# A change to a kernel

A Trainium2 kernel in raw Bass. Each change is traced through the code before it is run; then its result is given, and at the end why.

## The inputs

The reference program's inputs, by name, type and shape:

~~~text
x: float32 [3125, 128]
src: int32 [103125]
dst: int32 [103125]
edge_attr_32: float32 [103125, 32]
L0_gnn_Wq: float32 [256, 128]
L0_gnn_bq: float32 [256]
L0_gnn_Wk: float32 [256, 128]
L0_gnn_bk: float32 [256]
L0_gnn_Wv: float32 [256, 128]
L0_gnn_bv: float32 [256]
L0_gnn_We: float32 [256, 32]
L0_gnn_Wskip: float32 [128, 128]
L0_gnn_bskip: float32 [128]
L0_gnn_ln1_g: float32 [128]
L0_gnn_ln1_b: float32 [128]
L0_gnn_W1: float32 [256, 128]
L0_gnn_b1: float32 [256]
L0_gnn_W2: float32 [128, 256]
L0_gnn_b2: float32 [128]
L0_gnn_ln2_g: float32 [128]
L0_gnn_ln2_b: float32 [128]
L1_gnn_W0: float32 [128, 256]
L1_gnn_as0: float32 [4, 64]
L1_gnn_ad0: float32 [4, 64]
L1_gnn_b0: float32 [256]
L1_gnn_W1: float32 [256, 256]
L1_gnn_as1: float32 [4, 64]
L1_gnn_ad1: float32 [4, 64]
L1_gnn_b1: float32 [256]
L1_gnn_W2: float32 [256, 128]
L1_gnn_as2: float32 [4, 32]
L1_gnn_ad2: float32 [4, 32]
L1_gnn_b2: float32 [128]
L2_gnn_base_w_src: float32 [128, 128]
L2_gnn_spline_w_src: float32 [128, 128, 11]
L2_gnn_base_w_dst: float32 [128, 128]
L2_gnn_spline_w_dst: float32 [128, 128, 11]
L2_gnn_double_attn: float32 [1, 4, 32]
L2_gnn_bias: float32 [128]
L2_gnn_prelu_a: float32 []
L3_gnn_Wq: float32 [4, 128, 32]
L3_gnn_Wk: float32 [4, 128, 32]
L3_gnn_Wv: float32 [4, 128, 32]
~~~

## The kernel

This version passes the check below. Parts that the changes do not touch are left out, as marked.

~~~python
from contextlib import ExitStack
import numpy as np
import concourse.bass as bass
from concourse import mybir
F32 = mybir.dt.float32
I32 = mybir.dt.int32
BF16 = mybir.dt.bfloat16
ALU = mybir.AluOpType
ACT = mybir.ActivationFunctionType
X = mybir.AxisListType.X
P = 128
N = 3125
E = 103125
# ... lines 14 to 18 left out
NG = NB // G
NEG = -1e30
LOW = -1e38
NEG_SLOPE = 0.2
GE = 2 * P
CT = 24
GC = CT // 2
NGR = (E + NB * (GE - 1)) // GE
SIZES = [GC] * 34 + [7, 6, 6]
NCH = len(SIZES)
# ... lines 29 to 36 stand in the diff
OWN_AT = NCH % RING * CT
SLOTS = RING * GC
HALO = GE + 2
EPAIRS = E + 1 + GE + 2
ROW = CT + 2
assert BASE[NCH] == NGR and QN >= -(-NGR // RG) * RG and SHORT == list(range(FULL, NCH)) and SIZES == sorted(SIZES)[::-1]
assert NB % G == 0
class Ctx:
    def __init__(self, nc):
# ... lines 46 to 49 left out
    def sb(self, name, shape, dt=F32, stack=None):
        return (stack or self.keep).enter_context(self.nc.sbuf_tensor(name, shape, dt))
    def dram(self, name, shape, dt=F32):
        return self.nc.dram_tensor(name, shape, dt, kind="Internal").ap()
# ... lines 54 to 64 left out
    def sb(self, name, shape, dt=F32):
        return self.stack.enter_context(self.nc.sbuf_tensor(f"{self.name}_{name}", shape, dt))
# ... lines 67 to 76 left out
class Chain:
    def __init__(self, eng, sem, steps=None):
        self.eng, self.sem, self.steps, self.k, self.base, self.first = eng, sem, steps, 0, 0, steps is None
        self.fixed = steps is not None
# ... lines 81 to 103 left out
def behind(eng, sem, value):
    if not (isinstance(value, int) and value <= 0):
        eng.wait_ge(sem, value)
def bcast(ap, shape, axis):
    return ap.unsqueeze(axis).to_broadcast(shape)
def prepare(c, T, x_in, heads_in, dst_rows, pairs, W, table):
    nc = c.nc
    ph = Phase(c, "prep")
# ... lines 112 to 121 left out
    before = ph.sb("before", [NB, 1])
# ... lines 123 to 129 left out
    S = ph.sb("S", [P, NB + 1])
# ... lines 131 to 162 left out
    with nc.Block() as block:
        @block.gpsimd
        def _(g):
            g.iota(i_col[:], [[P, 1]], base=0, channel_multiplier=1).then_inc(s("iotas"), 1)
            g.iota(i_blk[:], [[P, 1]], base=0, channel_multiplier=P).then_inc(s("iotas"), 1)
            g.iota(i_row[:], [[1, P]], base=0, channel_multiplier=0).then_inc(s("iotas"), 1)
            g.iota(i_grp[:], [[P, QK]], base=0, channel_multiplier=1).then_inc(s("iotas"), 1)
# ... lines 170 to 184 left out
        def _(sp):
# ... lines 186 to 194 left out
            rows = d_pen.rearrange("(k q u) e -> u q k e", k=QK, u=2)
            for u in range(2):
                sp.dma_start(rows[u], penf[:, :, u * P:u * P + P + 1]).then_inc(s("pen_out"), 16)
# ... lines 198 to 201 left out
            for h in range(4):
                sp.dma_start(T.pen[h * ROW:h * ROW + CT, 0:FULL, :],
                             d_pen[0:FULL * CT, :].rearrange("(c t) e -> t c e", t=CT)).then_inc(s("pen_in"), 16)
                for k in SHORT:
                    sp.dma_start(T.pen[h * ROW:h * ROW + 2 * SIZES[k], k, :],
                                 d_pen[2 * BASE[k]:2 * BASE[k + 1], :]).then_inc(s("pen_in"), 16)
# ... lines 208 to 214 left out
        def _(pe):
# ... lines 216 to 232 left out
            pe.matmul(pt[:, 5, 0:NCH], T.ones[:], firsts[:, 0, :], start=True, stop=True).then_inc(s("firsts_ps"), 1)
            pe.wait_ge(s("firsts"), 2)
            pe.matmul(pt[:, 6, 0:NCH], T.ones[:], firsts[:, 1, :], start=True, stop=True).then_inc(s("firsts_ps"), 1)
# ... lines 236 to 238 left out
        def _(v):
# ... lines 240 to 288 left out
            v.nop(nofuse=True).then_inc(s("meta"), 1)
# ... lines 290 to 299 left out
            v.tensor_copy(srcf[:], gp[:, :, 1:GE + 1, 0]).then_inc(s("srcf"), 1)
            ch.link(v.tensor_tensor(newf[:], dstf[:, :, 1:GE + 2], dstf[:, :, 0:GE + 1], ALU.not_equal))
            v.tensor_scalar(penf[:], newf[:], LOW, None, ALU.mult).then_inc(s("penf"), 1)
            v.tensor_scalar(later, newf[:, :, 0:GE], 0.0, NEG, ALU.is_equal, ALU.mult).then_inc(s("later"), 1)
# ... lines 304 to 308 left out
            for n, tab in enumerate((T.rel, T.src, T.flag)):
# ... lines 310 to 314 left out
            for k in SHORT:
                v.tensor_copy(firsts[:, 0, k:k + 1], T.rel[0:1, 2 * BASE[k]:2 * BASE[k] + 1])
            v.tensor_copy(firsts[:, 0, 0:FULL], T.rel[0:1, 0:FULL * CT].rearrange("p (c t) -> p c t", t=CT)[:, :, 0]
# ... lines 318 to 321 left out
            for k in SHORT:
                v.tensor_copy(firsts[:, 1, k:k + 1], meta_row[:, BASE[k]:BASE[k] + 1, 0])
            v.tensor_copy(firsts[:, 1, 0:FULL], meta_row[:, 0:BASE[FULL], 0].rearrange("p (c g) -> p c g", g=GC)[:, :, 0]
                          ).then_inc(s("firsts"), 1)
            for d in range(2):
                at = 1 - d
                whole = meta_row[:, 0:BASE[FULL], 2 + 2 * d:4 + 2 * d].rearrange("p (c g) o -> p c g o", g=GC)
                v.tensor_copy(T.pent[:, 0:FULL, d, at:CT + at].rearrange("p c (g u) -> p c g u", u=2), whole)
                for k in SHORT:
                    n = 2 * SIZES[k]
                    v.tensor_copy(T.pent[:, k, d, at:n + at].rearrange("p (g u) -> p g u", u=2),
                                  meta_row[:, BASE[k]:BASE[k + 1], 2 + 2 * d:4 + 2 * d])
                    v.memset(T.pent[:, k, d, n + at:CT + at], 0.0)
            v.wait_ge(s("firsts_ps"), 2)
            v.tensor_copy(T.first[:], pt[:, 6, 0:NCH])
            v.tensor_scalar(T.chosen[:], pt[:, 5, 0:NCH], T.pid[:], None, ALU.is_equal).then_inc(s("chosen"), 1)
# ... lines 338 to 342 left out
                node_in.scalar(a, i)
            a.wait_ge(s("h_out"), 16 * NG)
    ph.close()
def message_pass(c, T, name, kind, H, C, W, F, table, nd, acc, attr=None, att=None, ring=None, own_to=None):
    nc = c.nc
    ph = Phase(c, name)
    s = ph.sem
    gat, conv, dot, gatv2 = [kind == k for k in ("gat", "conv", "dot", "gatv2")]
# ... lines 351 to 361 stand in the diff
    shrink = ph.sb("shrink", [P, H])
# ... lines 363 to 370 stand in the diff
        inval = ph.sb("inval", [P, CT])
        top1 = ph.sb("top1", [P, 1])
        most = ph.sb("most", [1, 4])
        delta = ph.sb("delta", [1, 2])
    else:
        low = ph.sb("low", [P, HT])
        shrink_log = ph.sb("shrink_log", [P, H])
        fwd, bwd, whole = [ph.sb(n, [HT, P]) for n in ("fwd", "bwd", "whole")]
# ... lines 379 to 387 left out
    if gat:
# ... lines 389 to 392 left out
        low_own = ph.sb("low_own", [P, HT])
    if not gatv2:
        p_sb = ph.sb("p_sb", [P, RING, HT])
    if dot:
        spare = T.flag[:]
        prod = spare[:, 0:4 * P].rearrange("p (b u f) -> p b u f", b=2, u=2)
        raw = spare[:, 4 * P:4 * P + HT]
    if conv:
# ... lines 401 to 406 stand in the diff
    with nc.Block() as block:
        @block.gpsimd
        def _(gp):
            for ch in range(NCH):
                r = ch % RING
                gp.wait_ge(s("ix"), ch + 1)
                for g in range(SIZES[ch]):
                    if ch >= RING:
                        gp.wait_ge(s("scat"), BASE[ch - RING] + g + 1)
                    gp.nop(nofuse=True)
                    for u in range(2):
                        t = 2 * g + u
                        width = P if conv else W
                        gp.indirect_dma_start(out=ring[:, r, t, 0:width], out_offset=None, in_=table[:, :],
                                              in_offset=bass.IndirectOffsetOnAxis(ap=ixb[:, r, t:t + 1], axis=0)
                                              ).then_inc(s(f"got{r * GC + g}"), 16)
        @block.sync
        def _(sp):
            def landed(ch):
                for g in range(SIZES[ch]):
# ... lines 427 to 433 stand in the diff
            def attributes(ch, r, g):
                n = BASE[ch] + g
                first = sp.value_load(T.e0[0:1, bass.ds(n, 1)], min_val=0, max_val=E)
                if ch >= RING:
                    sp.wait_ge(s("scat"), BASE[ch - RING] + g + 1)
# ... lines 439 to 457 stand in the diff
                for i in range(NG):
                    sp.wait_ge(s("scat"), BASE[NCH - RING + ((i + 1) * G - 1) // CT + 1])
                    own_rows(i, kept[:, OWN_AT:])
# ... lines 461 to 468 stand in the diff
        @block.vector
        def _(v):
# ... lines 471 to 480 stand in the diff
                    v.wait_ge(s(f"got{r * GC + g}"), 32 * use + 32)
                    v.wait_ge(s(f"attr_in{r * GC + g}"), 16 * use + 16)
                    behind(v, s("logits"), 2 * n)
                    for u in range(2):
                        t = 2 * g + u
                        v.wait_ge(s("ex"), 2 * n + u + 1)
                        for h in range(H):
                            last = v.scalar_tensor_tensor(junk[:, u, h, :], ring[:, r, t, :], 1.0,
                                                          ex_ps[:, 2 * (n % 2) + u, h * W:(h + 1) * W], ALU.mult, ALU.mult,
                                                          accum_out=lg[:, r, h * ROW + t:h * ROW + t + 1])
                        last.then_inc(s("logits"), 1)
                if dot:
                    val = prod[:, n % 2]
                    if at == 0:
                        v.wait_ge(s(f"got{r * GC + g}"), 32 * use + 32)
                        v.wait_ge(s("ex"), n + 1)
                        behind(v, s("logits"), n - 1)
                        v.nop(nofuse=True)
                        v.tensor_tensor(val, ring[:, r, 2 * g:2 * g + 2, 0:P],
                                        ex_ps[:, n % EXB, 0:2 * P].rearrange("p (u f) -> p u f", u=2), ALU.mult
                                        ).then_inc(s("prod"), 1)
                    if at == 1:
                        if g == 0:
                            behind(v, s("by_v"), i)
# ... lines 505 to 507 left out
                if gatv2:
                    val = z[:, n % 2].rearrange("p u (h c) -> p u h c", h=H)
                    if at == 0:
                        v.wait_ge(s(f"got{r * GC + g}"), 32 * use + 32)
                        v.wait_ge(s("ex"), n + 1)
                        behind(v, s("logits"), n - 1)
                        v.nop(nofuse=True)
                        v.tensor_tensor(z[:, n % 2], ring[:, r, 2 * g:2 * g + 2, :],
                                        ex_ps[:, n % EXB, 0:2 * F].rearrange("p (u f) -> p u f", u=2), ALU.add
                                        ).then_inc(s("z"), 1)
                    if at == 1:
# ... lines 519 to 522 left out
                    if at == 2:
                        if g == 0:
                            behind(v, s("by_v"), i)
# ... lines 526 to 528 left out
            def messages(i, r, g):
                if conv:
                    return
                if g == 0:
                    v.wait_ge(s("p"), (2 if gat else 1) * (i + 1))
                rows = ring[:, r, 2 * g:2 * g + 2, :]
                if gatv2:
                    rows = rows.rearrange("p u (h c) -> p u h c", h=H)
# ... lines 537 to 543 left out
            def add(i, g):
                m = BASE[i] + g
                block_of = v.value_load(T.blk[0:1, bass.ds(m, 1)], min_val=0, max_val=NB - 1)
                v.wait_ge(s("scat"), m + 1)
                v.nop(nofuse=True)
                v.wait_ge(s("added"), m + SCB)
                here = acc[:, bass.ds(block_of, 1), :].rearrange("p o f -> p (o f)")
                v.tensor_tensor(here, here, sc_ps[:, m % SCB, 0:F], ALU.add).then_inc(s("added"), 1)
            def shrink_sums(ch):
# ... lines 553 to 555 left out
                v.wait_ge(s("added"), BASE[ch] + SCB)
# ... lines 557 to 559 left out
                else:
                    here = acc[:, bass.ds(block_of, 1), :].rearrange("p o (h c) -> p (o h) c", h=H)
                    v.tensor_tensor(here, here, bcast(shrink[:], [P, H, F // H], 2), ALU.mult).then_inc(s("shrunk"), 1)
                v.wait_ge(s("shrunk"), ch + 1)
            def node_maxima(ch, r, at):
# ... lines 565 to 567 left out
                if at == -1:
                    mc.begin(ch)
                    if ct < CT:
                        for of in [leaky[:], own[:]] if gat else []:
                            v.memset(by_head(of)[:, :, ct:CT], LOW)
                        v.memset(by_head(lg[:, r if conv else 0, :])[:, :, ct:CT], LOW).then_inc(s("short"), 1)
                        v.wait_ge(s("short"), ch - FULL + 1)
                    if gat:
                        v.wait_ge(s("chunk_in"), ch + 1)
                        v.wait_ge(s("ex"), BASE[ch + 1])
# ... lines 578 to 593 left out
                    if dot:
                        v.wait_ge(s("logits"), BASE[ch + 1])
# ... lines 596 to 620 left out
                if at == 7:
                    v.wait_ge(s("whole_T"), ch + 1)
                    v.nop(nofuse=True)
                    maxima = mx_ps[:, WHOLE:WHOLE + HT]
                    if gat:
# ... lines 626 to 629 left out
                if at == 9:
                    v.wait_ge(s("delta_all"), ch + 1)
                    v.nop(nofuse=True)
                    coming = lg[0:1, (r + 1) % RING if conv else 0, :]
                    v.tensor_copy(by_head(coming)[:, :, CT + 1], by_head(runs[:, 0, 0:HT])[:, :, CT])
                    v.tensor_scalar(shrink_log[:], mx_ps[:, DELTA:DELTA + H], 0.0, T.chosen[:, bass.ds(ch, 1)],
                                    ALU.min, ALU.mult).then_inc(s("shrink_log"), 1)
            def all_maximum(ch, at):
                if at == -1:
                    mc.begin(ch)
                    ct = 2 * SIZES[ch]
                    mc.link(v.tensor_scalar(inval[:, 0:ct], T.rel[:, bass.ds(2 * BASE[ch], ct)], P - 0.5, NEG,
                                            ALU.is_gt, ALU.mult))
                    v.wait_ge(s("logits"), BASE[ch + 1])
                    behind(v, s("p"), ch)
                    v.nop(nofuse=True)
# ... lines 646 to 649 left out
                if at == 1:
# ... lines 651 to 656 left out
                if at == 3:
                    v.wait_ge(s("delta_all"), ch + 1)
                    v.nop(nofuse=True)
                    v.tensor_copy(T.level[:, ch, :], mx_ps[:, P:P + 2]).then_inc(s("low"), 1)
            def step(i, r, use, reads, maxima, sums_, before):
                part = lambda at: all_maximum(i - 1, at) if gatv2 else node_maxima(i - 1, (r - 1) % RING, at)
                read = SIZES[i] if reads else 0
                summed = SIZES[i - 2] if sums_ else 0
                if conv and sums_:
                    one_hot(i - 2, 0)
                if maxima:
                    part(-1)
# ... lines 669 to 674 stand in the diff
                        messages(i - 2, (r + 1) % RING, g)
                    if g < read:
                        logits(i, r, g, use, 1)
                    if g < 2 and before:
                        add(i - 3, SIZES[i - 3] - 2 + g)
                    if 2 <= g < summed:
                        add(i - 2, g - 2)
                    if g < read:
# ... lines 683 to 685 left out
                    if g == 1 and sums_:
                        shrink_sums(i - 2)
            if gat:
# ... lines 689 to 692 left out
            v.memset(acc, 0.0).then_inc(s("added"), SCB)
            if conv:
# ... lines 695 to 699 left out
            v.wait_ge(s("blank"), 1)
            steps(v, step)
            add(NCH - 1, SIZES[NCH - 1] - 2)
            add(NCH - 1, SIZES[NCH - 1] - 1)
            v.wait_ge(s("added"), NGR + SCB)
        @block.tensor
        def _(pe):
            def expand(i, r, g, use):
# ... lines 708 to 744 stand in the diff
                    if conv:
                        pe.wait_ge(s("logits"), 2 * BASE[ch + 1])
                        if ch >= FULL:
                            pe.wait_ge(s("short"), ch - FULL + 1)
                    else:
                        pe.wait_ge(s("by_v"), ch + 1)
                    behind(pe, s("shrink_log"), ch)
                    pe.nop(nofuse=True)
                    pe.transpose(mx_ps[0:HT, V_T:V_T + P], lg[:, r if conv else 0, :], T.ident[:]).then_inc(s("v_T"), 1)
                if at == 2:
                    pe.wait_ge(s("ends"), 2 * ch + 2)
                    pe.nop(nofuse=True)
                    pe.transpose(row_of(0), fwd[:, P - 1:P], T.turn[0:HT, 0:HT])
                    pe.transpose(row_of(1), bwd[:, 0:1], T.ident[0:HT, 0:HT]).then_inc(s("rows_T"), 1)
                if at == 4:
                    pe.wait_ge(s("runs"), 2 * ch + 2)
                    pe.nop(nofuse=True)
# ... lines 762 to 764 left out
                if at == 6:
                    pe.wait_ge(s("whole"), ch + 1)
                    pe.nop(nofuse=True)
                    pe.transpose(mx_ps[:, WHOLE:WHOLE + HT], whole[:], T.ident[0:HT, 0:HT]).then_inc(s("whole_T"), 1)
                if at == 8:
                    pe.wait_ge(s("delta"), ch + 1)
                    pe.nop(nofuse=True)
                    pe.matmul(mx_ps[:, DELTA:DELTA + H], T.ones[:], delta[:], start=True, stop=True
                              ).then_inc(s("delta_all"), 1)
            def all_maximum(ch, at):
                if at == 0:
                    pe.wait_ge(s("by_v"), ch + 1)
                    pe.nop(nofuse=True)
                    pe.transpose(mx_ps[0:1, 0:P], top1[:], T.ident[:]).then_inc(s("v_T"), 1)
                if at == 2:
                    pe.wait_ge(s("delta"), ch + 1)
                    pe.nop(nofuse=True)
                    pe.matmul(mx_ps[:, P:P + 2], T.ones[:], delta[:], start=True, stop=True).then_inc(s("delta_all"), 1)
            def step(i, r, use, reads, maxima, sums_, before):
                read = SIZES[i] if reads else 0
                summed = SIZES[i - 2] if sums_ else 0
                if reads and not gat:
                    expand(i, r, 0, use)
                for g in range(GC):
                    if gat and 0 < g < read:
                        expand(i, r, g, use)
                    if not gat and g + 1 < read:
                        expand(i, r, g + 1, use)
                    if maxima:
                        if gatv2:
                            all_maximum(i - 1, g)
                        else:
                            node_maxima(i - 1, (r - 1) % RING, g)
                    if g < summed:
                        scatter(i - 2, (r + 1) % RING, g)
                    if gat and g == 0 and read:
                        expand(i, r, 0, use)
            steps(pe, step)
        @block.scalar
        def _(a):
            def turned_one_hot(i, g):
# ... lines 806 to 836 stand in the diff
                    a.wait_ge(s("p"), i + 1)
                behind(a, s("scat"), m - 1)
                a.nop(nofuse=True)
                for u in range(2):
                    t = 2 * g + u
                    for h in range(H):
                        last = a.activation(msgs[:, m % 2, u, h * W:(h + 1) * W], ring[:, r, t, :], ACT.Copy,
                                            scale=p_sb[:, r, h * ROW + t:h * ROW + t + 1])
                last.then_inc(s("msg"), 1)
            def indices(ch, r):
                a.copy(ixb[:, r, 0:2 * SIZES[ch]], T.src[:, bass.ds(2 * BASE[ch], 2 * SIZES[ch])]).then_inc(s("ix"), 1)
            def tile_passes(ch):
                a.copy(pen[:], T.pen[0:HT, bass.ds(ch, 1), :].rearrange("p o e -> p (o e)")).then_inc(s("passes"), 1)
                a.copy(passes[:].rearrange("p d (h t) -> p d h t", h=H),
                       T.pent[:, bass.ds(ch, 1), :, :].rearrange("p o d t -> p (o d) t").unsqueeze(2)
                       .to_broadcast([1, 2, H, ROW])).then_inc(s("passes"), 1)
            def weights(ch, r):
                ct = 2 * SIZES[ch]
                if gat:
                    a.wait_ge(s("low"), 2 * ch + 1)
                    a.nop(nofuse=True)
# ... lines 858 to 862 left out
                a.nop(nofuse=True)
                if gatv2:
                    a.activation(ring[:, r, 0:ct, :].rearrange("p t (h c) -> p t h c", h=H)[:, :, :, C],
                                 lg[:, 0, 0:H * ct].rearrange("p (t h) -> p t h", h=H), ACT.Exp,
                                 bias=T.level[:, ch, 0:1]).then_inc(s("p"), 1)
# ... lines 868 to 870 left out
                if ch + RING < NCH:
                    indices(ch + RING, r)
                if not gatv2:
                    tile_passes(ch + 1)
            def shrinks(ch):
                a.wait_ge(s("shrink_log"), ch + 1)
                a.nop(nofuse=True)
                a.activation(shrink[:], shrink_log[:], ACT.Exp).then_inc(s("shrink"), 1)
            def step(i, r, use, reads, maxima, sums_, before):
# ... lines 880 to 886 stand in the diff
                        weights(i - 1, (r - 1) % RING)
                    if maxima and g == 11 and not gatv2:
                        shrinks(i - 1)
            for r in range(RING):
                indices(r, r)
            if not gatv2:
                tile_passes(0)
            steps(a, step)
    ph.close()
LN_EPS = 1e-5
class Dense:
    def __init__(self, c, T, name, acc=None, ph=None, pt=None):
        self.c, self.T, self.nc = c, T, c.nc
        self.ph = ph or Phase(c, name)
        self.s, self.sb = self.ph.sem, self.ph.sb
        self.pt = self.ph.ps("pt", [P, 8, 512]) if pt is None else pt
# ... lines 903 to 907 left out
    def group(self, ap, i):
        return ap[:, bass.ds(i * G, G)]
    def hT_slot(self, j):
        return self.pt[:, 5 + j // 4, (j % 4) * P:(j % 4) * P + P]
    def norm_vector(self, v, ch, i, src, out, tag, relu=False, gain=None, shift=None):
# ... lines 913 to 916 left out
        v.nop(nofuse=True)
# ... lines 918 to 921 left out
        if gain is None:
# ... lines 923 to 928 left out
        for j in range(G):
            rstd = small[:, 2, j:j + 1]
            if gain is None:
# ... lines 932 to 943 left out
        self.T, self.W, self.s, self.pt, self.table = T, W, ph.sem, pt, table
        sb = ph.sb
# ... lines 946 to 1017 left out
def node_after_conv(c, T, W, acc, table):
    H, C, HC = 2, 160, 256
    ph = Phase(c, "conv_out")
    s, sb = ph.sem, ph.sb
# ... lines 1022 to 1041 left out
    rows = sb("rows", [P, G, 4, 66])
# ... lines 1043 to 1047 left out
    with c.nc.Block() as block:
# ... lines 1049 to 1058 left out
        def _(sp):
# ... lines 1060 to 1064 left out
            for i in range(NG):
                sp.wait_ge(s("rows"), i + 1)
                sp.dma_start(rows_of(table, i), rows[:].rearrange("p g h c -> p g (h c)")).then_inc(s("rows_out"), 16)
            sp.wait_ge(s("rows_out"), 16 * NG)
        @block.vector
        def _(v):
            ch = Chain(v, s("dve"))
            ch.begin(0)
            def attention(i):
                mine = acc[:, blocks(i)]
# ... lines 1075 to 1106 left out
            def last_norms(i):
# ... lines 1108 to 1119 left out
                v.nop(nofuse=True).then_inc(s("x1"), 1)
# ... lines 1121 to 1126 left out
            v.memset(att[:, :, 66], 1.0).then_inc(s("one"), 1)
            v.wait_ge(s("one"), 1)
# ... lines 1129 to 1212 left out
        def _(a):
# ... lines 1214 to 1221 left out
            def next_h(i):
                a.wait_ge(s("shift3"), i + 1)
                for j in range(G):
                    last = a.activation(h[:, j, :], T.xs[:, i * G + j, :], ACT.Relu, bias=shift3[:, j:j + 1],
                                        scale=std[:, 2, j:j + 1])
                last.then_inc(s("h"), 1)
            def take_up(i):
                a.wait_ge(s("up_ps"), i + 1)
                for m in range(2):
                    a.activation(up[:, m, 0:4, :], pt[:, m, :].rearrange("p (g n) -> p g n", g=4), ACT.Identity,
                                 bias=w["b1"][:, m:m + 1])
                    last = a.activation(up[:, m, 4, :], pt[:, 2, m * P:(m + 1) * P], ACT.Identity, bias=w["b1"][:, m:m + 1])
                last.then_inc(s("up"), 1)
            def take_rows(i):
# ... lines 1236 to 1239 left out
                a.copy(rows[:, :, :, 0:64], pt[:, 3:8, 0:HC].rearrange("p g (h c) -> p g h c", h=4)).then_inc(s("rows"), 1)
            a.wait_ge(s("one"), 1)
# ... lines 1242 to 1261 left out
def with_self_loop(v, ch, i, acc, own, loop_part, total, rden, H, C):
    grp = acc[:, i * G:(i + 1) * G]
    mine = own[:, i * G:(i + 1) * G, :].rearrange("p g (h c) -> p g h c", h=H)
# ... lines 1265 to 1269 left out
def node_between_gats(c, T, W, name, bias_n, w_n, as_n, ad_n, HC, acc, ring, table):
    H, C = 4, 64
    CO = HC // H
    ph = Phase(c, name)
    s, sb = ph.sem, ph.sb
# ... lines 1275 to 1277 left out
    bias = sb("bias", [P, 2])
# ... lines 1279 to 1287 left out
    rows = back[:, n_hT:n_hT + n_rows].rearrange("p (b g h c) -> p b g h c", b=2, g=G, h=H)
# ... lines 1289 to 1291 left out
    with c.nc.Block() as block:
        @block.sync
        def _(sp):
# ... lines 1295 to 1297 left out
            sp.dma_start(bias[:], W[bias_n]).then_inc(s("bias_in"), 16)
            for i in range(NG):
                sp.wait_ge(s("rows"), i + 1)
# ... lines 1301 to 1305 left out
        def _(gp):
            for i in range(NG):
                mine = own[:, blocks(i), :].rearrange("p g (h c) -> p g h c", h=H)
# ... lines 1309 to 1313 left out
        def _(v):
# ... lines 1315 to 1327 left out
            last.then_inc(s("one"), 1)
# ... lines 1329 to 1359 left out
        def _(a):
            def take_turned(i):
                a.wait_ge(s("hT_ps"), i + 1)
                behind(a, s("xp_ps"), i - 1)
                for m in range(2):
                    a.activation(hT[:, i % 2, m, 0:4, :], pt[:, 5 + m, :].rearrange("p (g n) -> p g n", g=4), ACT.Relu,
                                 bias=bias[:, m:m + 1])
                    last = a.activation(hT[:, i % 2, m, 4, :], pt[:, 7, m * P:(m + 1) * P], ACT.Relu, bias=bias[:, m:m + 1])
                last.then_inc(s("hT"), 1)
            def take_rows(i):
# ... lines 1370 to 1373 left out
                a.copy(rows[:, i % 2, :, :, 0:CO], pt[:, 0:G, 0:HC].rearrange("p g (h c) -> p g h c", h=H)
                       ).then_inc(s("rows"), 1)
            a.wait_ge(s("one"), 1)
# ... lines 1377 to 1395 left out
def node_kan(c, T, W, acc, own, table, att):
    H, C = 4, 32
    HC = H * (C + 1)
    ph = Phase(c, "kan")
    s, sb = ph.sem, ph.sb
# ... lines 1401 to 1414 left out
    hT, ex = sb("hT", [P, G * P]), sb("ex", [P, G * P])
# ... lines 1416 to 1420 left out
    rows = sb("rows", [P, G, HC])
    blocks = lambda i: slice(i * G, (i + 1) * G)
    with c.nc.Block() as block:
        @block.sync
        def _(sp):
# ... lines 1426 to 1428 left out
            for i in range(NG):
                sp.wait_ge(s("both"), i + 1)
                sp.dma_start(rows_of(table, i), rows[:]).then_inc(s("both_out"), 16)
            sp.wait_ge(s("both_out"), 16 * NG)
        @block.gpsimd
        def _(gp):
            def self_loops(i):
                mine = own[:, blocks(i), :].rearrange("p g (h c) -> p g h c", h=H)
# ... lines 1437 to 1450 left out
        def _(v):
# ... lines 1452 to 1475 left out
            def gates(i):
                v.wait_ge(s("ex"), i + 1)
# ... lines 1478 to 1542 left out
        def _(a):
            ch = Chain(a, s("act"))
            ch.begin(0)
            def next_h(i):
                a.wait_ge(s("shift"), i + 1)
                for j in range(G):
                    last = a.activation(T.hs[:, i * G + j, :], T.xs[:, i * G + j, :], ACT.Relu, bias=shift[:, j:j + 1],
                                        scale=std[:, j:j + 1])
# ... lines 1551 to 1554 left out
            def features(i):
# ... lines 1556 to 1560 left out
                a.activation(ex[:], hT[:], ACT.Exp, scale=-1.0).then_inc(s("ex"), 1)
# ... lines 1562 to 1564 left out
            def squares(n):
# ... lines 1566 to 1568 left out
                a.nop(nofuse=True).then_inc(s("near2"), 1)
                a.activation(cube2[:, n % 3], near2[:, n % 3], ACT.Square, scale=6.0 ** -0.5).then_inc(s("square2"), 1)
                a.wait_ge(s("near1"), n + 1)
                a.activation(cube1[:, n % 2], near1[:, n % 2], ACT.Square, scale=(4.0 / 6.0) ** 0.5).then_inc(s("square1"), 1)
            def results(i):
# ... lines 1574 to 1576 left out
                a.copy(rows[:], pt[:, 0:G, 0:HC]).then_inc(s("both"), 1)
# ... lines 1578 to 1593 left out
def node_after_kan(c, T, W, acc, table):
    H, C = 4, 32
# ... lines 1596 to 1598 left out
    bias = d.sb("bias", [P, P])
# ... lines 1600 to 1615 left out
    rows = d.sb("rows", [P, 2, G, P + H * (C + 1)])
    val = rows[:, :, :, P:].rearrange("p b g (h c) -> p b g h c", h=H)
    with c.nc.Block() as block:
        @block.sync
        def _(sp):
            sp.dma_start(w[:], W["L3_w"]).then_inc(s("weights_in"), 16)
            sp.dma_start(bias[:], W["L2_bias"].partition_broadcast(P)).then_inc(s("weights_in"), 16)
            sp.dma_start(slope[:], W["L2_prelu_a"].partition_broadcast(P)).then_inc(s("weights_in"), 16)
            for i in range(NG):
                sp.wait_ge(s("qvk"), i + 1)
                sp.dma_start(rows_of(table, i), rows[:, i % 2]).then_inc(s(f"qvk_out{i % 2}"), 16)
# ... lines 1627 to 1629 left out
        def _(v):
            ch = Chain(v, s("dve"))
            ch.begin(0)
            for b in range(2):
                v.memset(val[:, b, :, :, C], 1.0).then_inc(s("one"), 1)
# ... lines 1635 to 1639 left out
            v.tensor_scalar(rise[:], level[:], -1.0, T.level[:, NCH - 1, 0:1], ALU.mult, ALU.add).then_inc(s("rise"), 1)
# ... lines 1641 to 1646 left out
            for i in range(NG):
                mine = sums[:, i * G:(i + 1) * G]
# ... lines 1649 to 1673 left out
        def _(a):
            a.wait_ge(s("one"), 2)
# ... lines 1676 to 1678 left out
            for i in range(NG):
# ... lines 1680 to 1687 left out
                a.copy(rows[:, i % 2, :, 0:P], pt[:, 0:G, 0:P]).then_inc(s("qvk"), 1)
    d.ph.close()
def node_out(c, T, acc, out):
    H, C = 4, 32
    ph = Phase(c, "out")
# ... lines 1693 to 1718 left out
def build(nc, A, out):
    c = Ctx(nc)
    T = Tables()
    T.ident = c.sb("ident", [P, P])
    T.ones = c.sb("ones", [1, P])
    T.iota = c.sb("iota", [P, P])
    T.turn = c.sb("turn", [4 * ROW, 4 * ROW])
    T.pid = c.sb("pid", [P, 1])
    T.one = c.sb("one", [P, 1])
    T.xs = c.sb("xs", [P, NB, P])
    T.hs = c.sb("hs", [P, NB, P])
    T.src = c.sb("src", [P, 2 * QN], I32)
    T.rel = c.sb("rel", [P, 2 * QN])
    T.flag = c.sb("flag", [P, 2 * QN])
    T.blk = c.sb("blk", [1, QN], I32)
    T.e0 = c.sb("e0", [1, QN], I32)
    T.chosen = c.sb("chosen", [P, NCH])
    T.first = c.sb("first", [P, NCH])
    T.level = c.sb("level", [P, NCH, 2])
    T.pen = c.sb("pen", [4 * ROW, NCH + 1, P + 1])
# ... lines 1739 to 1744 stand in the diff
    nodes = ExitStack()
    T.nd322 = c.sb("nd322", [P, NB, 322], stack=nodes)
    prepare(c, T, A["x"], A["heads"], A["dst_rows"], A["pairs"], A, tab[128])
    message_pass(c, T, "conv", "conv", 2, 160, 161, 322, tab[128], T.nd322[:], acc[:], attr=A["attr"])
    nodes.close()
    node_after_conv(c, T, A, acc[:], tab[264])
    sums.close()
    acc = c.sb("acc264", [P, NB * 272])
    att = c.sb("att", [P, P])
    sums_of = lambda f: acc[:, 0:NB * f].rearrange("p (b f) -> p b f", f=f)
    for n, after in (("gat0", ("mid0", "L1_b0", "L1_W1", "L1_as1", "L1_ad1", 256)),
                     ("gat1", ("mid1", "L1_b1", "L1_W2", "L1_as2", "L1_ad2", 128))):
        with ExitStack() as kept:
            ring = c.sb(f"{n}_ring", [P, RING * CT, 264], stack=kept)
            message_pass(c, T, n, "gat", 4, 64, 264, 264, tab[264], T.nd24[:], sums_of(264), ring=ring[:])
            node_between_gats(c, T, A, *after, sums_of(264), ring[:], tab[264 if n == "gat0" else 136])
    spare = acc[:, NB * 136:].rearrange("p (b f) -> p b f", f=136)
    message_pass(c, T, "gat2", "gat", 4, 32, 136, 136, tab[136], T.nd24[:], sums_of(136), own_to=spare)
    T.nd = c.sb("nd", [P, NB, 132])
# ... lines 1764 to 1769 left out
def arrange(inputs):
# ... lines 1771 to 1779 left out
    ea = np.zeros((E + GE, 32), a["edge_attr_32"].dtype)
# ... lines 1781 to 1822 left out
~~~

## The check

Each version is built for the chip and then run in the instruction-level simulator with its race detector on. The run must end, and the outputs must be finite and agree with the reference within bounds. A version can fail by a data race, a semaphore race, a deadlock, NaN or inf, wrong values, a read of memory that it has not written, or a refusal by the build. The simulator fills memory that was never written with NaN and refuses most reads of bytes that still belong to an earlier tile.

## Change 1, to the kernel above

~~~diff
--- before.py
+++ after.py
@@ -29,8 +29,9 @@
 BASE = [sum(SIZES[:k]) for k in range(NCH + 1)]
 SHORT = [k for k in range(NCH) if SIZES[k] < GC]
 FULL = SHORT[0]
-RG = 6
+RG = 4
 RB = 2
+OHB = 3
 QK = 4
 QN = QK * P
 RING = 3
@@ -351,11 +352,15 @@
     HT = H * ROW
     kept = ring
     ring = ph.sb("ring", [P, RING, CT, W]) if kept is None else kept.rearrange("p (r t) w -> p r t w", r=RING)
-    rel_row = ph.sb("rel_row", [P, RB, RG, 2 * P], BF16)
-    OHB = 2 if conv else 4
-    ohT = ph.sb("ohT", [P, OHB, 2, P], BF16 if gat else F32)
-    oh = ph.sb("oh", [P, 4, 2, P])
-    offT = ph.sb("offT", [P, 2, 2 * P], BF16)
+    if conv:
+        rel_row = ph.sb("rel_row", [P, RB, RG, 2 * P], BF16)
+        ohT = ph.sb("ohT", [P, OHB, 2, P])
+        ohT16 = ph.sb("ohT16", [P, OHB, 2 * P], BF16)
+        oh = ph.sb("oh", [P, OHB, 2, P])
+        offT = ph.sb("offT", [P, OHB, 2 * P], BF16)
+    else:
+        turned = ph.sb("turned", [P, RB, RG, 2, P], BF16 if gat else F32)
+        plain = ph.sb("plain", [P, RB, RG, 2, P])
     EXB, SCB = {"gat": (2, 4), "conv": (2, 3), "dot": (3, 3), "gatv2": (3, 3)}[kind]
     ixb = ph.sb("ixb", [P, RING, CT], I32)
     lg = ph.sb("lg", [P, RING if conv else 1, HT])
@@ -363,8 +368,6 @@
     ex_ps = ph.ps("ex_ps", [P, 4 if conv else EXB, 512])
     sc_ps = ph.ps("sc_ps", [P, SCB, 512])
     mx_ps = ph.ps("mx_ps", [P, 512])
-    if not conv:
-        off = ph.sb("off", [P, 2, 2, P], BF16)
     if gatv2:
         z = ph.sb("z", [P, 2, 2, F])
         raw = ph.sb("raw", [P, H * CT])
@@ -401,6 +404,7 @@
         junk = ph.sb("junk", [P, 2, H, W])
         msgs = ph.sb("msgs", [P, 2, 2, F])
     tiles_in = lambda ap, ct: by_head(ap)[:, :, 0:ct]
+    one_group = lambda ap, n: ap[n // RG, :, n % RG * GE:(n % RG + 1) * GE]
     def steps(eng, step):
         for i in range(NCH + 2):
             step(i, i % RING, i // RING, i < NCH, 0 < i <= NCH, i > 1, i > 2)
@@ -427,7 +431,7 @@
                     sp.wait_ge(s(f"got{ch % RING * GC + g}"), 32 * (ch // RING) + 32)
                 sp.nop(nofuse=True).then_inc(s("chunk_in"), 1)
             def numbers(k):
-                behind(sp, s("ohT"), RG * (k - RB + 1))
+                behind(sp, s("offT"), RG * (k - RB + 1))
                 sp.dma_start(rel_row[:, k % RB].rearrange("p g e -> p (g e)"),
                              T.d_rel[RG * k:RG * (k + 1), :].rearrange("g e -> (g e)").partition_broadcast(P)
                              ).then_inc(s(f"rel_in{k % RB}"), 16)
@@ -439,19 +443,58 @@
                 sp.dma_start(ring[:, r, 2 * g:2 * g + 2, P:P + 32],
                              attr[bass.ds(first, GE), :].rearrange("(u p) f -> p u f", p=P)
                              ).then_inc(s(f"attr_in{r * GC + g}"), 16)
+            def keep_turned(n):
+                b = n % OHB
+                sp.wait_ge(s("ohT"), n + 1)
+                sp.dma_start(one_group(T.d_turned32, n), ohT[:, b].rearrange("p u e -> p (u e)")
+                             ).then_inc(s(f"turned32_out{b}"), 16)
+                sp.wait_ge(s("ohT16"), n + 1)
+                sp.dma_start(one_group(T.d_turned16, n), ohT16[:, b]).then_inc(s(f"turned16_out{b}"), 16)
+            def keep_plain(m):
+                sp.wait_ge(s("oh"), m + 1)
+                sp.dma_start(one_group(T.d_plain, m), oh[:, m % OHB].rearrange("p u e -> p (u e)")
+                             ).then_inc(s(f"plain_out{m % OHB}"), 16)
+            def turned_in(k):
+                behind(sp, s("ex"), RG * (k - RB + 1))
+                n = min(RG, NGR - RG * k)
+                sp.dma_start(turned[:, k % RB, 0:n].rearrange("p g u e -> p (g u e)"),
+                             (T.d_turned16 if gat else T.d_turned32)[k, :, 0:n * GE]).then_inc(s(f"turned_in{k % RB}"), 16)
+            def plain_in(k):
+                behind(sp, s("scat"), RG * (k - RB + 1))
+                n = min(RG, NGR - RG * k)
+                sp.dma_start(plain[:, k % RB, 0:n].rearrange("p g u e -> p (g u e)"), T.d_plain[k, :, 0:n * GE]
+                             ).then_inc(s(f"plain_in{k % RB}"), 16)
             def own_rows(i, to):
                 sp.dma_start(to[:, i * G:(i + 1) * G, :], rows_of(table, i)).then_inc(s("own_in"), 16)
-            for ch in range(NCH):
-                for g in range(SIZES[ch]):
-                    if (BASE[ch] + g) % RG == 0:
-                        numbers((BASE[ch] + g) // RG)
+            if conv:
+                for k in range(RB):
+                    numbers(k)
+                for ch in range(RING):
+                    for g in range(SIZES[ch]):
+                        attributes(ch, ch, g)
+            for i in range(NCH + 2):
+                for g in range(GC):
+                    n = BASE[i] + g if i < NCH and g < SIZES[i] else None
+                    m = BASE[i - 2] + g if i > 1 and g < SIZES[i - 2] else None
                     if conv:
-                        attributes(ch, ch % RING, g)
-                if gat and ch:
-                    landed(ch - 1)
-                if ch == RING and own_to is not None:
-                    for i in range(NG):
-                        own_rows(i, own_to)
+                        if n is not None:
+                            keep_turned(n)
+                            if n % RG == RG - 1 and RG * (n // RG + RB) < NGR:
+                                numbers(n // RG + RB)
+                        if m is not None:
+                            keep_plain(m)
+                            if i + 1 < NCH and g < SIZES[i + 1]:
+                                attributes(i + 1, (i + 1) % RING, g)
+                    else:
+                        if n is not None and n % RG == 0:
+                            turned_in(n // RG)
+                        if m is not None and m % RG == 0:
+                            plain_in(m // RG)
+                if gat and 0 < i < NCH:
+                    landed(i - 1)
+                if i == RING and own_to is not None:
+                    for j in range(NG):
+                        own_rows(j, own_to)
             if gat:
                 landed(NCH - 1)
             if kept is not None:
@@ -461,8 +504,16 @@
             if gat:
                 sp.wait_ge(s("own_in"), 16 * NG)
             for b in range(RB):
-                sp.wait_ge(s(f"rel_in{b}"), 16 * len(range(b, -(-NGR // RG), RB)))
+                batches = len(range(b, -(-NGR // RG), RB))
+                if conv:
+                    sp.wait_ge(s(f"rel_in{b}"), 16 * batches)
+                else:
+                    sp.wait_ge(s(f"turned_in{b}"), 16 * batches)
+                    sp.wait_ge(s(f"plain_in{b}"), 16 * batches)
             if conv:
+                for b in range(OHB):
+                    for out in ("turned32_out", "turned16_out", "plain_out"):
+                        sp.wait_ge(s(f"{out}{b}"), 16 * len(range(b, NGR, OHB)))
                 for b in range(SLOTS):
                     uses = [ch for ch in range(b // GC, NCH, RING) if SIZES[ch] > b % GC]
                     sp.wait_ge(s(f"attr_in{b}"), 16 * len(uses))
@@ -471,10 +522,18 @@
             mc = Chain(v, s("dve_max"), {"gat": 5, "dot": 2, "conv": 2, "gatv2": 6}[kind])
             def one_hot(i, g):
                 m = BASE[i] + g
+                if m >= OHB:
+                    v.wait_ge(s(f"plain_out{m % OHB}"), 16 * (m // OHB))
                 for u in range(2):
-                    last = v.tensor_scalar(oh[:, m % 4, u, :], T.iota[:], T.rel[:, bass.ds(m * 2 + u, 1)], None,
+                    last = v.tensor_scalar(oh[:, m % OHB, u, :], T.iota[:], T.rel[:, bass.ds(m * 2 + u, 1)], None,
                                            ALU.is_equal)
                 last.then_inc(s("oh"), 1)
+            def turned_half(i, g):
+                n = BASE[i] + g
+                if n >= OHB:
+                    v.wait_ge(s(f"turned16_out{n % OHB}"), 16 * (n // OHB))
+                v.wait_ge(s("offT"), n + 1)
+                v.tensor_scalar(ohT16[:, n % OHB, :], offT[:, n % OHB, :], 0.0, None, ALU.is_equal).then_inc(s("ohT16"), 1)
             def logits(i, r, g, use, at):
                 n = BASE[i] + g
                 if conv and at == 0:
@@ -669,6 +728,8 @@
                 for g in range(GC):
                     if conv and g + 1 < summed:
                         one_hot(i - 2, g + 1)
+                    if conv and g < read:
+                        turned_half(i, g)
                     if g < read:
                         logits(i, r, g, use, 0)
                     if g < summed:
@@ -708,37 +769,49 @@
                 n = BASE[i] + g
                 block_of = pe.value_load(T.blk[0:1, bass.ds(n, 1)], min_val=0, max_val=NB - 1)
                 mine = nd[:, bass.ds(block_of, 1), :].rearrange("p o w -> p (o w)")
-                pe.wait_ge(s("ohT"), n + 1)
+                if conv:
+                    pe.wait_ge(s("ohT"), n + 1)
+                    which = ohT[:, n % OHB]
+                else:
+                    if n % RG == 0:
+                        pe.wait_ge(s(f"turned_in{n // RG % RB}"), 16 * (n // RG // RB) + 16)
+                    which = turned[:, n // RG % RB, n % RG]
                 pe.nop(nofuse=True)
                 if gat:
                     for u in range(2):
                         t = 2 * g + u
                         at = t % 12 * 24
-                        last = pe.matmul(ex_ps[:, t // 12, at:at + 24], ohT[:, n % OHB, u, :], mine, start=True, stop=True)
+                        last = pe.matmul(ex_ps[:, t // 12, at:at + 24], which[:, u, :], mine, start=True, stop=True)
                     last.then_inc(s("ex"), 1)
                 if dot or gatv2:
                     behind(pe, s("prod" if dot else "z"), n - EXB + 1)
                     pe.nop(nofuse=True)
                     width = P if dot else F
                     for u in range(2):
-                        last = pe.matmul(ex_ps[:, n % EXB, u * width:(u + 1) * width], ohT[:, n % OHB, u, :],
+                        last = pe.matmul(ex_ps[:, n % EXB, u * width:(u + 1) * width], which[:, u, :],
                                          mine[:, 0:width], start=True, stop=True)
                     last.then_inc(s("ex"), 1)
                 if conv:
                     for u in range(2):
                         behind(pe, s("logits"), 2 * n - 3 + u)
                         pe.nop(nofuse=True)
-                        pe.matmul(ex_ps[:, 2 * (n % 2) + u, 0:F], ohT[:, n % OHB, u, :], mine, start=True, stop=True
+                        pe.matmul(ex_ps[:, 2 * (n % 2) + u, 0:F], which[:, u, :], mine, start=True, stop=True
                                   ).then_inc(s("ex"), 1)
             def scatter(i, r, g):
                 m = BASE[i] + g
-                pe.wait_ge(s("oh"), m + 1)
+                if conv:
+                    pe.wait_ge(s("oh"), m + 1)
+                    which = oh[:, m % OHB]
+                else:
+                    if m % RG == 0:
+                        pe.wait_ge(s(f"plain_in{m // RG % RB}"), 16 * (m // RG // RB) + 16)
+                    which = plain[:, m // RG % RB, m % RG]
                 pe.wait_ge(s("msg"), m + 1)
                 pe.wait_ge(s("added"), m + 1)
                 pe.nop(nofuse=True)
                 for u in range(2):
                     rows = msgs[:, m % 2, u, :] if conv else ring[:, r, 2 * g + u, W - F:W]
-                    last = pe.matmul(sc_ps[:, m % SCB, 0:F], oh[:, m % 4, u, :], rows, start=(u == 0), stop=(u == 1))
+                    last = pe.matmul(sc_ps[:, m % SCB, 0:F], which[:, u, :], rows, start=(u == 0), stop=(u == 1))
                 last.then_inc(s("scat"), 1)
             def node_maxima(ch, r, at):
                 if at == 0:
@@ -806,31 +879,17 @@
                 n = BASE[i] + g
                 if n % RG == 0:
                     a.wait_ge(s(f"rel_in{n // RG % RB}"), 16 * (n // RG // RB) + 16)
+                behind(a, s("ohT16"), n - OHB + 1)
                 a.nop(nofuse=True)
-                a.activation(offT[:, n % 2, :], rel_row[:, n // RG % RB, n % RG, :], ACT.Abs, bias=T.pid[:],
+                a.activation(offT[:, n % OHB, :], rel_row[:, n // RG % RB, n % RG, :], ACT.Abs, bias=T.pid[:],
                              scale=-1.0).then_inc(s("offT"), 1)
-            def one_hot(m):
-                for u in range(2):
-                    last = a.activation(off[:, m % 2, u, :], T.iota[:], ACT.Abs, bias=T.rel[:, bass.ds(m * 2 + u, 1)],
-                                        scale=-1.0)
-                last.then_inc(s("off"), 1)
-            def one_hots(i, g, reads, sums_):
-                n, m = BASE[i] + g if reads else None, BASE[i - 2] + g if sums_ else None
-                if reads:
-                    turned_one_hot(i, g)
-                if sums_ and not conv:
-                    one_hot(m)
-                if reads:
-                    a.wait_ge(s("offT"), n + 1)
-                    behind(a, s("ex"), (2 if conv else 1) * (n - OHB + 1))
-                    a.nop(nofuse=True)
-                    a.activation(ohT[:, n % OHB].rearrange("p u e -> p (u e)"), offT[:, n % 2, :], ACT.Relu, bias=T.one[:],
-                                 scale=-1.0).then_inc(s("ohT"), 1)
-                if sums_ and not conv:
-                    a.wait_ge(s("off"), m + 1)
-                    behind(a, s("scat"), m - 3)
-                    a.nop(nofuse=True)
-                    a.activation(oh[:, m % 4], off[:, m % 2], ACT.Relu, bias=T.one[:], scale=-1.0).then_inc(s("oh"), 1)
+                a.wait_ge(s("offT"), n + 1)
+                behind(a, s("ex"), 2 * (n - OHB + 1))
+                if n >= OHB:
+                    a.wait_ge(s(f"turned32_out{n % OHB}"), 16 * (n // OHB))
+                a.nop(nofuse=True)
+                a.activation(ohT[:, n % OHB].rearrange("p u e -> p (u e)"), offT[:, n % OHB, :], ACT.Relu, bias=T.one[:],
+                             scale=-1.0).then_inc(s("ohT"), 1)
             def messages(i, r, g):
                 m = BASE[i] + g
                 if g == 0:
@@ -880,7 +939,8 @@
                 read = SIZES[i] if reads else 0
                 summed = SIZES[i - 2] if sums_ else 0
                 for g in range(GC):
-                    one_hots(i, g, g < read, g < summed)
+                    if conv and g < read:
+                        turned_one_hot(i, g)
                     if conv and g < summed:
                         messages(i - 2, (r + 1) % RING, g)
                     if maxima and g == (5 if gatv2 else 9):
@@ -1739,6 +1799,9 @@
     T.pent = c.sb("pent", [1, NCH + 1, 2, ROW])
     T.nd24 = c.sb("nd24", [P, NB, 24], BF16)
     T.d_rel = c.dram("d_rel", [QN, GE], BF16)
+    T.d_turned16 = c.dram("d_turned16", [-(-NGR // RG), P, RG * GE], BF16)
+    T.d_turned32 = c.dram("d_turned32", [-(-NGR // RG), P, RG * GE])
+    T.d_plain = c.dram("d_plain", [-(-NGR // RG), P, RG * GE])
     tab = {w: c.dram(f"tab{w}", [NP_, w]) for w in (128, 264, 136, 132, 260)}
     sums = ExitStack()
     acc = c.sb("acc322", [P, NB, 322], stack=sums)
~~~

### Trace

**1. The diff in order.**
- Constants: `RG` 6 to 4, new `OHB = 3`.
- Buffers: conv gets `rel_row` [2,4,256] BF16, `ohT`, `ohT16`, `oh` and `offT` with 3 slots each. `oh` falls from 4 slots to 3, while `ohT` rises from 2 and `offT` from 2. The other kinds get `turned` and `plain`, 2 batches of 4 groups. `off` goes.
- `one_group` indexes DRAM [batch, P, 4*256].
- SP: `numbers` now waits on `offT`. New are `keep_turned`, `keep_plain`, `turned_in`, `plain_in`, a new main loop and final waits.
- Vector: `one_hot` gains a `plain_out` wait and 3 slots. New `turned_half`.
- PE: `expand` and `scatter` choose `which`.
- ACT: conv only builds `offT` and `ohT`; the off/oh path goes.
- Build: three DRAM tensors.

**2. Sizes.** The sum of `SIZES` is 34*12+19 = 427 = NGR, so there are 107 batches and 428 rows, within QN = 512. Conv bytes before: 6144+2048+4096+1024 = 13312. After: 4096+3072+1536+3072+1536 = 13312. Gat goes from 14336 to 4096+8192 = 12288. Dot and gatv2 go from 16384 to 16384. No space is added in SBUF.

**3. Shapes and DRAM.** For n = 426, `one_group` gives batch 106, columns 512:768. The last load takes `min(4, 427-424)` = 3 groups, columns 0:768, all written. BF16 stores come from BF16 `ohT16` and F32 stores from F32 `ohT` and `oh`, so no DMA on SP casts. The `turned` tile is BF16 for gat, beside BF16 `nd24`. The conv block ends with waits on all nine output semaphores: slot 0 has 143 uses, slots 1 and 2 have 142. The later loads find finished data.

**4. `rel_row`.** k = 0 and 1 load first. At n = 3, `numbers(2)` waits `offT` >= 4*(2-2+1) = 4, which is groups 0..3, the readers of slot 0. At n = 7, `numbers(3)` waits for 8. The last trip k = 106 is issued at n = 419 (4*106 = 424 < 427) and waits 420. The ACT read of n = 8 waits `rel_in0` >= 32. This closes.

**5. `offT`, `ohT`, `ohT16`.** ACT at n rewrites `offT[n%3]` after `behind(a, s("ohT16"), n - OHB + 1)`, at n = 3 a wait for 1, so the vector's read of group 0 is over. The other reader, the Relu of group 0, is earlier on ACT's strict FIFO queue than the Abs of group 1, whose `offT` increment ACT itself waits for before the Relu of group 1. `ohT` slot 0 at n = 3 waits `ex` >= 2, both expands of group 0, and `turned32_out0` >= 16. `ohT16` at n = 3 waits `turned16_out0` >= 16, its only reader. Middle trip n = 200: slot 2, wait 16*66, which covers groups 2..197. All have a closing line.

**6. Could SP's queue form a cycle?** At step i, trip g, SP waits `ohT` and `ohT16` of n, then `oh` of m, then in `attributes(i+1, ...)` waits `scat` >= BASE[i-2]+g+1 = m+1. `scatter(m)` on PE follows `expand(n+1)`, which needs `ohT` of n+1. ACT then waits `turned32_out` of group n-2, stored two SP trips earlier, behind only `scat` of m-3. The vector's `one_hot(m+1)` waits the store of m-2, likewise two trips back. At the first sums step i = 2, groups 24 and on behave the same. No cycle shows.

**7. Who still reads an `oh` slot when it is rewritten?** The slot has two readers: the store in `keep_plain`, and PE's `scatter` through `which = oh[:, m % OHB]`. The new line `v.wait_ge(s(f"plain_out{m % OHB}"), 16 * (m // OHB))` covers the store. Nothing in `one_hot` waits on `scat`, so PE's read must be covered by the vector's position.

The vector's trip g is: `one_hot(i - 2, g + 1)`, `turned_half`, `logits`, then `add(i - 2, g - 2)`, whose `v.wait_ge(s("scat"), m + 1)` proves scatter g-2 done. With i = 2:
- start: one_hot 0, slot 0
- g = 0: one_hot 1, slot 1
- g = 1: one_hot 2, slot 2
- g = 2: one_hot 3, slot 0 again, then `add(0, 0)` waits `scat` >= 1.

The rewrite for group 3 stands before the first wait for scatter 0. With the old four slots, slot 0 came back with one_hot 4 at g = 3, after that add. That margin was exactly one trip and is gone.

**8. Is scatter 0 ordered by another path?** PE in step 2: expand(24), then trip 0: expand(25), node_maxima at 0, scatter 0; trip 1: expand(26), scatter 1.
- The vector at g = 1 waits `ex` for group 25 at most (`2 * n + u + 1` = 52). PE issues that expand before scatter 0.
- `plain_out0` >= 16 needs only `oh` >= 1 and SP's arrival there. SP waits `scat` >= 1 in `attributes(3, 0, 0)`, after issuing `keep_plain(0)`.
- `turned_half` at g = 1 waits `offT` >= 26, set by ACT before `messages` for group 1. ACT's `messages` for group 0 waits `scat` >= -1, which is nothing.
- `turned16_out` for n = 25 names the store of group 22, earlier still.
- `attr_in` and `got` for chunk 2 are first uses.
- `shrink_sums` at g = 1 has its printed waits on `added` and `shrunk`, both vector counters; its left-out lines presumably concern `shrink`.
- The maxima transpose PE issues at 0 also precedes scatter 0; the next printed PE part is at 2.

No printed chain carries scatter 0 to the vector by g = 2.

**9. Middle and last trips.** At step 10, g = 5, m = 101: one_hot 102 rewrites slot 0, whose reader is scatter 99. The last add was group 98 (g = 4). ACT's `messages` for 99 waits `scat` >= 98, one short too. At g = 0 of a step, one_hot BASE+1 stands before `add(i - 3, SIZES[i - 3] - 2)`, so the gap also crosses chunk borders. Some trips may be covered by a maxima wait, such as one on `rows_T`, but g = 2 is not.

**10. Remaining places.** In gat, `turned_in(k)` waits `ex` >= 4(k-1), the last reader of the batch two back; k = 2 waits 4. `plain_in(2)` waits `scat` >= 4. PE waits `turned_in0` >= 32 at n = 8, and the later groups of a batch follow in queue order. SP's wait for `ex` of n-5 precedes any blocked scatter. For `ohT16`, the `is_equal` with 0.0 on |rel - pid| gives exact 0/1. These close.

**11. Weighing.** Space, loads, stores and the queue order hold. The fault is the vector's write of `oh[:, m % 3]` against PE's read three groups earlier. The store's completion delays it and usually lets PE finish, so values would likely be right, yet no semaphore orders the pair. The race detector is expected to report it in conv, at group 3. An ordering in a left-out line is the remaining chance of a pass. Forecast: a data race in SBUF.

Verdict before the run: it fails with a data race (chance of passing: 17 in 100).

### Result

The version failed with a data race.

~~~text
RaceCondition: Single-core race (core 0)
WRITE(conv_oh) without proper synchronization with prior op READ(conv_oh) which is PE instruction #213, but this WRITE is only synchronized with PE instructions through #212.
Prior Instruction I-30109 :  PE Matmult out=[dt.float32@conv_sc_ps_set:[[1536, 128], [1, 322]]] in=[dt.float32@conv_msgs_set:[[1288, 128], [1, 322]], dt.float32@conv_oh_set:[[768, 128], [1, 128]]] start_tensor_calc=True stop_tensor_calc=False tile_size=(128, 128) tile_position=(0, 0) 
Current Instruction I-13670 : DVE TensorScalarPtr wait:S[conv_plain_out0]>=16 out=[dt.float32@conv_oh_set:[[768, 128], [1, 128]]] in=[dt.float32@iota_set:[[128, 128], [1, 128]], dt.float32@rel_set+6:[[1024, 128], [1, 1]]] op0=AluOpType.is_equal reverse0=False op1=AluOpType.bypass reverse1=False apply_transpose=False is_tensor_scalar_addr=False is_scalar_tensor_tensor=False is_tensor_tensor_scan=False negate_second_output=False 
~~~

## Trying a fix

Step 7 names the fault: the vector's one_hot for group 3 rewrites slot 0 (columns 0 to 127) after `conv_plain_out0` >= 16, unordered behind PE #213, group 0's first scatter matmul; #212 is the last synchronized. A `scat` wait must cover it. `landed` also moves; the forecast says why.

~~~diff
--- before.py
+++ after.py
@@ -474,4 +474,6 @@
                         attributes(ch, ch, g)
             for i in range(NCH + 2):
+                if gat and 0 < i <= NCH:
+                    landed(i - 1)
                 for g in range(GC):
                     n = BASE[i] + g if i < NCH and g < SIZES[i] else None
@@ -491,11 +493,7 @@
                         if m is not None and m % RG == 0:
                             plain_in(m // RG)
-                if gat and 0 < i < NCH:
-                    landed(i - 1)
                 if i == RING and own_to is not None:
                     for j in range(NG):
                         own_rows(j, own_to)
-            if gat:
-                landed(NCH - 1)
             if kept is not None:
                 for i in range(NG):
@@ -523,4 +521,5 @@
             def one_hot(i, g):
                 m = BASE[i] + g
+                behind(v, s("scat"), m - OHB + 1)
                 if m >= OHB:
                     v.wait_ge(s(f"plain_out{m % OHB}"), 16 * (m // OHB))
~~~

Group 3 now waits `scat` >= 1, after both matmuls. Scatter m-3 needs only earlier vector trips, so no cycle. A hidden gat deadlock is likely: at i = 1, g = 8, `turned_in(5)` waits `ex` >= 16, PE first waits `by_v`, which likely follows `chunk_in`, raised by `landed(0)` after that loop. Raising it first breaks the cycle; its gathers need only scatters of chunk i-4. Left-out waits and untested later phases remain the risk. Chance of passing: 82 in 100.

The patched version passed the check.

The run confirms the patched version as a whole, which was not run on a chip. The `scat` wait cures the race, at `one_hot`'s lead over old scatters. The `landed` hunk was not tested alone, and its `by_v` link is a guess at left-out lines; it gives up issuing a step's gat loads before the previous chunk's gathers land. "need only scatters of chunk i-4" is false: `gp.wait_ge(s("ix"), ch + 1)` stands there too.

## Why change 1 failed

The rule comes from the code and the message: before an engine's compute rewrites a slot that a DMA store and another engine read, a wait or an explicit drain must put each reader's last read before the rewrite. Before the change `oh` had four slots, so slot 0 returned with group 4 at g = 3, after `add(0, 0)` had waited for its scatter.

The overview page of the Trainium skill adds that engines run in parallel and that unsynchronised access to the same memory is a real hazard. A chip could multiply by group 3's one-hot; the store's delay makes that less likely but does not exclude it.

The trace in hindsight. Steps 7 and 8 decided it, and they hold.

Step 9 is false in "one short too": `messages` for 99 waits `scat` >= 98, while scatter 99 needs 100, two short.

Steps 10 ("These close") and 11 ("the queue order hold") miss gat. The forecast's case in step 1 rests on a left-out line for `by_v`, but step 2 has the same fault in lines that are mostly printed: SP's `plain_in(2)` waits `scat` >= 4 before `landed(1)`. The vector's `part(-1)` waits `chunk_in` >= 2 before it issues `messages(0, ...)`, which scatter 3 needs. Step 10's "SP's wait for `ex` of n-5 precedes any blocked scatter" is false there too: at i = 2, g = 8, `turned_in(8)` waits `ex` >= 28 ahead of `plain_in(2)`, and `expand` for group 27 follows scatter 0 on PE. The vector's increment of `msg` for gat stands in a left-out line; with it there, this is a deadlock; no run showed it, because conv fails first and the patched version already moves `landed(i - 1)` to the start of each step. That move concerns gat alone and plays no part in the conv race.

Step 8 guessed at the left-out lines of `shrink_sums`, and step 9 at a maxima wait. The first result settles that none covers group 3.

To carry over. When a buffer loses a slot and gains a second reader, check the rewrite against every reader, and recount which earlier wait in the writer's program order had covered the old one. When loads gain waits on a queue that also signals arrivals, trace whether those waits need that signal.
